# A change to a kernel

A Trainium2 kernel in raw Bass. Each change is traced through the code before it is run; then its result is given, and at the end why.

## The inputs

From the reference program:

~~~python
kernel_name = 'mk_vit_tower_cls_d4_tok_img768_r4_821ad7'
~~~

The reference program's inputs, by name, type and shape:

~~~text
x: float32 [32, 3, 112, 112]
cls_tok: float32 [1, 1, 192]
L0_tok_ln_weight: float32 [3840]
L0_tok_ln_bias: float32 [3840]
L0_tok_proj_weight: float32 [192, 3840]
L0_tok_proj_bias: float32 [192]
L0_attn_A_log: float32 [192, 16]
L0_attn_D_param: float32 [192]
L0_attn_W_bc: float32 [192, 32]
L0_attn_W_dt: float32 [192, 48]
L0_attn_W_dtp: float32 [48, 192]
L0_attn_b_dt: float32 [192]
L0_attn_rms_scale: float32 [192]
L0_ffn_enc_w: float32 [192, 64]
L0_ffn_enc_b: float32 [64]
L0_ffn_sw_w: float32 [64, 8]
L0_ffn_sw_b: float32 [8]
L0_ffn_w1: float32 [8, 192, 64]
L0_ffn_b1: float32 [8, 64]
L0_ffn_w2: float32 [8, 64, 192]
L0_ffn_b2: float32 [8, 192]
L1_attn_Wq: float32 [192, 192]
L1_attn_bq: float32 [192]
L1_attn_Wk: float32 [192, 192]
L1_attn_bk: float32 [192]
L1_attn_Wv: float32 [192, 192]
L1_attn_bv: float32 [192]
L1_ffn_ln1_g: float32 [192]
L1_ffn_ln1_b: float32 [192]
L1_ffn_qkv_w: float32 [576, 192]
L1_ffn_proj_w: float32 [192, 192]
L1_ffn_proj_b: float32 [192]
L1_ffn_ln2_g: float32 [192]
L1_ffn_ln2_b: float32 [192]
L1_ffn_gate_w: float32 [8, 192]
L1_ffn_gate_b: float32 [8]
L1_ffn_w1: float32 [8, 768, 192]
L1_ffn_b1: float32 [8, 768]
L1_ffn_w2: float32 [8, 192, 768]
L1_ffn_b2: float32 [8, 192]
L2_attn_Wq: float32 [192, 192]
L2_attn_bq: float32 [192]
L2_attn_Wkv: float32 [192, 384]
L2_attn_bkv: float32 [384]
L2_attn_Wproj: float32 [192, 192]
L2_attn_bproj: float32 [192]
L2_attn_scale: float32 [1, 12, 1, 1]
L2_ffn_w_router: float32 [192, 8]
L2_ffn_wi: float32 [8, 192, 768]
L2_ffn_wo: float32 [8, 768, 192]
L3_attn_g_mamba: float32 [192]
L3_attn_w_in: float32 [192, 768]
L3_attn_conv_w: float32 [384, 4]
L3_attn_conv_b: float32 [384]
L3_attn_w_xproj: float32 [384, 33]
L3_attn_w_dt: float32 [1, 384]
L3_attn_b_dt: float32 [384]
L3_attn_A_log: float32 [384, 16]
L3_attn_D_skip: float32 [384]
L3_attn_w_out: float32 [384, 192]
L3_attn_g_moe: float32 [192]
L3_attn_w_router: float32 [192, 8]
L3_attn_g_exp: float32 [8, 192]
L3_attn_w1: float32 [8, 192, 768]
L3_attn_w3: float32 [8, 192, 768]
L3_attn_w2: float32 [8, 768, 192]
L3_ffn_router_w: float32 [16, 192]
L3_ffn_w1: float32 [16, 768, 192]
L3_ffn_v1: float32 [16, 768, 192]
L3_ffn_w2: float32 [16, 192, 768]
~~~

## The kernel

This version passes the check below. Parts that the changes do not touch are left out, as marked.

~~~python
import math
from contextlib import ExitStack, contextmanager
import numpy as np
import concourse.bass as bass
from concourse import mybir
F32 = mybir.dt.float32
BF16 = mybir.dt.bfloat16
ALU = mybir.AluOpType
ACT = mybir.ActivationFunctionType
AX = mybir.AxisListType
IMAGES, SEQ, DIM = 32, 50, 192
TOKENS = IMAGES * SEQ
TILE = 2 * SEQ
TILES = TOKENS // TILE
HALF = DIM // 2
CHUNK = 4 * TILE
CHUNKS = TOKENS // CHUNK
PATCH, CHANNELS, SHIFTS, GRID = 16, 3, 5, 7
# ... lines 19 to 26 left out
LINE = DIM + REST
class Steps:
    def __init__(self, engine, sem):
        self.engine, self.sem, self.done, self.offset = engine, sem, 0, None
# ... lines 31 to 34 left out
    def enter(self, index, per):
        self.per, self.start, self.offset = per, self.done, index * per
        return self
    def leave(self, count):
        assert self.done - self.start == self.per, (self.done - self.start, self.per)
        self.done, self.offset = self.start + count * self.per, None
# ... lines 41 to 46 left out
        self.xT = sb("xT", [128, 2, TOKENS + 2 * TILE])
        self.bank = [stack.enter_context(nc.psum_tensor(f"bank{i}", [128, 512], F32)) for i in range(8)]
        self.old, self.theirs, self.new, self.mine = ExitStack(), [], ExitStack(), []
        self.loaded = self.sem("constants_loaded", lasting=True)
        self.passed = self.sem("passed", lasting=True)
# ... lines 52 to 55 left out
        for name, (at, shape) in where.items():
            self.w[name] = columns_of(self.consts, at, shape)
    def sbuf(self, name, shape, stack=None, dtype=F32):
        self.tensors += 1
        return (stack or self.stack).enter_context(self.nc.sbuf_tensor(f"{name}_{self.tensors}", shape, dtype))
    def sem(self, name, lasting=False):
        self.sems += 1
        stack = self.stack if lasting else self.new
        sem = stack.enter_context(self.nc.semaphore(f"{name}_{self.sems}"))
        if not lasting:
            self.mine.append(sem)
        return sem
# ... lines 68 to 72 left out
                def _(sp):
                    for sem in self.theirs:
                        sp.sem_clear(sem)
# ... lines 76 to 83 left out
def flat(ap):
    return ap.rearrange("p a b -> p (a b)")
def embed(t):
    nc = t.nc
    DEPTH = 4
    with ExitStack() as st:
# ... lines 90 to 105 left out
        step, var_done, root_done = t.sem("step"), t.sem("var_done"), t.sem("root_done")
# ... lines 107 to 109 left out
        with t.block() as block:
            @block.sync
            def _(sp):
# ... lines 113 to 117 left out
                for n in range(TILES):
                    if n == DEPTH:
                        sp.wait_ge(rows_done, 1)
                        for image in range(2):
                            sp.dma_start(rows[SEQ * image:SEQ * image + 1, 1, :], args["cls"][0]).then_inc(cls_in, 16)
# ... lines 123 to 131 left out
            def _(dve):
# ... lines 133 to 162 left out
                def scale(g):
# ... lines 164 to 219 left out
def normalise(t, src, eps, *, keep=None, centred=True, gain=None, bias=None, feature_major=True, wide=False):
    nc = t.nc
    DEPTH = 4
    with ExitStack() as st:
# ... lines 224 to 226 left out
        xs = t.sbuf("xs", [TILE, DEPTH, LINE if wide else DIM], st)
        bn_done, mv_done, step = t.sem("bn_done"), t.sem("mv_done"), t.sem("step")
# ... lines 229 to 231 left out
        with t.block() as block:
            @block.vector
            def _(dve):
                one = Steps(dve, step)
                with dve.Fori(0, TILES // 4) as i:
                    for u in range(4):
                        nc.vector.bn_stats(bn[:, bass.ds(4 * i + u, 1), :],
                                           src[:, bass.ds(4 * i + u, 1), :]).then_inc(bn_done, 1)
# ... lines 240 to 251 left out
                with dve.Fori(0, TILES // DEPTH) as i:
                    for u in range(DEPTH):
# ... lines 254 to 258 left out
                        if wide:
                            nc.vector.tensor_scalar(xs[:, u:u + 1, DIM:LINE], src[:, at, 128:DIM], mv[:, at, 0:1], sd[:, 2, at],
                                                    ALU.subtract, ALU.mult)
                        if centred:
                            nc.vector.tensor_scalar(xs[:, u:u + 1, 0:DIM], src[:, at, :], mv[:, at, 0:1], sd[:, 2, at],
                                                    ALU.subtract, ALU.mult).then_inc(scaled, 1)
                        else:
                            nc.vector.tensor_scalar(xs[:, u:u + 1, :], src[:, at, :], sd[:, 2, at], None,
                                                    ALU.mult).then_inc(scaled, 1)
            @block.gpsimd
            def _(pool):
                if keep is not None:
                    pool.sem_inc(kept, DEPTH)
                    with pool.Fori(0, TILES // DEPTH) as i:
                        for u in range(DEPTH):
                            pool.wait_ge(scaled, DEPTH * i + u + 1)
                            pool.sem_inc(t.passed, 1)
                            nc.gpsimd.tensor_copy(keep[:, bass.ds(DEPTH * i + u, 1), :], xs[:, u:u + 1, :]).then_inc(kept, 1)
            @block.scalar
            def _(act):
                act.wait_ge(var_done, 1)
                nc.scalar.activation(sd[:, 1, :], sd[:, 0, :], ACT.Sqrt).then_inc(root_done, 1)
                if feature_major:
                    act.sem_inc(copied, DEPTH)
                    with act.Fori(0, TILES // DEPTH) as i:
                        for u in range(DEPTH):
                            act.wait_ge(turned, DEPTH * (i + 1) + u + 1)
                            at = bass.ds(TILE * (DEPTH * i + u), TILE)
                            parts = 128 if wide else HALF
                            from_psum = t.bank[u][0:parts, 0:2 * TILE].rearrange("p (k n) -> p k n", k=2)
                            if gain is None:
                                act.sem_inc(t.passed, 1)
                                nc.scalar.activation(t.xT[0:parts, :, at], from_psum, ACT.Identity).then_inc(copied, 1)
                            else:
                                for k in range(2):
                                    act.sem_inc(t.passed, 1)
                                    last = nc.scalar.activation(
                                        t.xT[0:HALF, k:k + 1, at], from_psum[:, k:k + 1, :], ACT.Identity,
                                        scale=gain[0:HALF, k:k + 1], bias=bias[0:HALF, k:k + 1] if bias is not None else 0.0)
                                last.then_inc(copied, 1)
            @block.tensor
            def _(pe):
                if feature_major:
                    pe.sem_inc(turned, DEPTH)
                    with pe.Fori(0, TILES // DEPTH) as i:
                        for u in range(DEPTH):
                            pe.wait_ge(scaled, DEPTH * i + u + 1)
                            pe.wait_ge(copied, DEPTH * i + u + 1)
                            for k in range(2):
                                part = 128 if wide else HALF
# ... lines 309 to 363 stand in the diff
    with ExitStack() as inner:
        rest = t.sbuf("rest", [2 * STATES, TOKENS], inner)
        part = t.sbuf("part", [2 * STATES, TOKENS], inner, BF16)
        step = t.sem("step")
        with t.block() as block:
            @block.vector
            def _(dve):
                one = Steps(dve, step)
                nc.vector.tensor_copy(select[:], t.w["select"][:])
                nc.vector.tensor_copy(select_pair[:], t.w["select"].rearrange("p (a b) -> p a b", b=2).unsqueeze(3)
                                      .to_broadcast([6 * STATES, STATES, 2, REST]))
                one(nc.vector.tensor_copy(thirds[0:2 * STATES, :], bc[0:2 * STATES, :]))
                one(nc.vector.tensor_tensor(rest[:], bc[0:2 * STATES, :], thirds[0:2 * STATES, :], ALU.subtract))
                one(nc.vector.tensor_copy(part[:], rest[:]))
                nc.vector.tensor_copy(thirds[2 * STATES:4 * STATES, :], part[:])
                one(nc.vector.tensor_tensor(rest[:], rest[:], part[:], ALU.subtract))
# ... lines 380 to 384 left out
def bilinear_scan(t, u, rate, coef, bc, direct, gain, y):
# ... lines 386 to 389 left out
    with ExitStack() as st:
        thirds = t.sbuf("thirds", [6 * STATES, TOKENS], st, BF16)
        select = t.sbuf("select", [6 * STATES, 2 * STATES], st, BF16)
        select_pair = t.sbuf("select_pair", [6 * STATES, STATES, 2, REST], st, BF16)
        split_thirds(t, bc, thirds, select, select_pair)
# ... lines 395 to 403 left out
        with t.block() as block:
            @block.tensor
            def _(pe):
                pe.sem_inc(summed, SLOTS)
                pe.wait_ge(fold_done, 1)
                with pe.Fori(0, CHUNKS) as c:
                    at = bass.ds(CHUNK * c, CHUNK)
# ... lines 411 to 417 left out
                    def spread_b(j):
                        pe.wait_ge(w2_done, c * jobs + j - 1 + SLOTS)
                        pe.sem_inc(t.passed, 1)
                        spread_row(bankB[j % 2], j, 0).then_inc(b_spread, 1)
                    def spread_c(j):
                        pe.wait_ge(g_done, c * jobs + j - 1 + SLOTS)
                        pe.sem_inc(t.passed, 1)
# ... lines 425 to 442 left out
            def _(act):
# ... lines 444 to 447 left out
                with act.Fori(0, CHUNKS) as c:
                    at = bass.ds(CHUNK * c, CHUNK)
                    def logarithm(j):
                        act.wait_ge(r_done, c * jobs + j + 1)
                        act.sem_inc(t.passed, 1)
                        nc.scalar.activation(den[:, j % SLOTS, :], rate[:, group(j), at], ACT.Ln,
                                             scale=coef[:, j:j + 1], bias=1.0).then_inc(den_done, 1)
                    def invert(j):
# ... lines 456 to 458 left out
                        nc.scalar.activation(r[:, j % SLOTS, :], den[:, j % SLOTS, :], ACT.Exp, scale=-1.0).then_inc(r_done, 1)
                    def decay(j):
# ... lines 461 to 463 left out
                        nc.scalar.activation(per_image(decays[j % DECAYS]), per_image(r[:, j % SLOTS, :]),
                                             ACT.Identity, scale=2.0, bias=w["minus_one"]).then_inc(a_done, 1)
# ... lines 466 to 473 left out
            def _(pool):
                pool.sem_inc(w1_done, SLOTS)
                with pool.Fori(0, CHUNKS) as c:
                    at = bass.ds(CHUNK * c, CHUNK)
                    for j in range(jobs):
                        pool.wait_ge(r_done, c * jobs + j + 1 + SLOTS)
                        pool.wait_ge(w2_done, c * jobs + j + 1)
                        pool.sem_inc(t.passed, 1)
                        nc.gpsimd.tensor_tensor(w1[:, j % SLOTS, :], u[:, group(j), at], r[:, j % SLOTS, :],
                                                ALU.mult).then_inc(w1_done, 1)
# ... lines 484 to 521 left out
def scan(t, u, rate, coef, bc, direct, gain, y, bilinear):
    nc = t.nc
    parts, groups = u.shape[0], u.shape[1]
# ... lines 525 to 527 left out
    with ExitStack() as st:
        thirds = t.sbuf("thirds", [6 * STATES, TOKENS], st, BF16)
        select = t.sbuf("select", [6 * STATES, 2 * STATES], st, BF16)
        with ExitStack() as inner:
            rest = t.sbuf("rest", [2 * STATES, TOKENS], inner)
            part = t.sbuf("part", [2 * STATES, TOKENS], inner, BF16)
            step = t.sem("step")
            with t.block() as block:
                @block.vector
                def _(dve):
                    one = Steps(dve, step)
                    nc.vector.tensor_copy(select[:], t.w["select"][:])
                    one(nc.vector.tensor_copy(thirds[0:2 * STATES, :], bc[0:2 * STATES, :]))
                    one(nc.vector.tensor_tensor(rest[:], bc[0:2 * STATES, :], thirds[0:2 * STATES, :], ALU.subtract))
                    one(nc.vector.tensor_copy(part[:], rest[:]))
                    nc.vector.tensor_copy(thirds[2 * STATES:4 * STATES, :], part[:])
                    one(nc.vector.tensor_tensor(rest[:], rest[:], part[:], ALU.subtract))
                    nc.vector.tensor_copy(thirds[4 * STATES:6 * STATES, :], rest[:])
# ... lines 546 to 560 left out
        with t.block() as block:
            @block.tensor
            def _(pe):
                pe.sem_inc(summed, SLOTS)
                with pe.Fori(0, CHUNKS) as c:
# ... lines 566 to 576 left out
                    def spread_b(n):
                        if bilinear:
                            pe.wait_ge(w2_done, c * jobs + (n - 1) * groups + SLOTS)
                        else:
                            pe.wait_ge(b_copied, c * STATES + n + 2)
                        pe.sem_inc(t.passed, 1)
                        spread_row(bankB[n % len(bankB)], n).then_inc(b_spread, 1)
                    spread_b(0)
                    for n in range(STATES):
                        if n + 1 < STATES:
                            spread_b(n + 1)
                        pe.wait_ge(g_done, c * jobs + (n - 1) * groups + SLOTS)
# ... lines 589 to 596 left out
            def _(act):
# ... lines 598 to 603 left out
                with act.Fori(0, CHUNKS) as c:
                    at = bass.ds(CHUNK * c, CHUNK)
                    def logarithm(j):
# ... lines 607 to 609 left out
                        nc.scalar.activation(den[:, j % SLOTS, :], rate[:, g, at], ACT.Ln,
                                             scale=coef[:, g, n:n + 1], bias=1.0).then_inc(den_done, 1)
# ... lines 612 to 712 left out
def add_back(t, y, dst, weights=None, widths=None, ones_row=False):
    nc = t.nc
    parts, groups = y.shape[0], y.shape[1]
# ... lines 716 to 721 left out
            def _(pool):
                if ones_row:
                    nc.gpsimd.memset(t.xT[HALF:HALF + 1, :, 0:TOKENS], 1.0)
            @block.scalar
            def _(act):
                with act.Fori(0, TILES // 2) as i:
                    for v in range(2):
                        act.wait_ge(turned, 2 * i + v + 1)
                        act.sem_inc(t.passed, 1)
                        nc.scalar.activation(ys[:, v], y[:, :, bass.ds(TILE * (2 * i + v), TILE)],
                                             ACT.Identity).then_inc(staged, 1)
# ... lines 733 to 748 left out
            def _(dve):
                dve.sem_inc(added, 2)
                with dve.Fori(0, TILES // 2) as i:
                    for v in range(2):
                        dve.wait_ge(turned, 2 * i + v + 3)
                        tile = dst[:, bass.ds(2 * i + v, 1), :]
                        nc.vector.tensor_tensor(tile, tile, t.bank[v][0:TILE, 0:DIM].unsqueeze(1), ALU.add).then_inc(added, 1)
# ... lines 756 to 758 left out
def layer0_mixer(t):
    nc, w = t.nc, t.w
    normalise(t, t.h, 1e-5, wide=True)
    with ExitStack() as st:
        bc = t.sbuf("bc", [2 * STATES, TOKENS], st)
        rate = t.sbuf("rate", [128, 2, TOKENS], st)
        u = t.sbuf("u", [128, 2, TOKENS], st)
        coef = t.sbuf("coef", [128, JOBS0], st)
        with ExitStack() as inner:
            low = t.sbuf("low", [RANK, TOKENS], inner)
            mag, e, w_, ln, d, inv = (t.sbuf(n, [128, 2, 2, CHUNK], inner) for n in ("mag", "e", "w_", "ln", "d", "inv"))
# ... lines 770 to 777 left out
            steps = range(CHUNKS + 3)
            live = lambda c: 0 <= c < CHUNKS
            with t.block() as block:
# ... lines 781 to 808 left out
                def _(act):
                    nc.scalar.preload_act_table_set("natural_log_exp_and_others")
                    nc.scalar.activation(coef[:], w["L0_A_job"], ACT.Exp).then_inc(coef_done, 1)
                    for n in steps:
# ... lines 813 to 820 left out
                        if live(n):
# ... lines 822 to 824 left out
                            for k in range(2):
                                nc.scalar.activation(mag[:, n % 2, k, :], bank_up[n % 2][k][:, 0:CHUNK], ACT.Abs,
                                                     bias=w["L0_b_dt"][:, k:k + 1]).then_inc(mag_done, 1)
# ... lines 828 to 856 left out
                def _(pool):
                    for k in range(2):
                        xk = t.xT[:, k, 0:TOKENS].rearrange("p (b t) -> p b t", t=SEQ)
                        uk = u[:, k, :].rearrange("p (b t) -> p b t", t=SEQ)
                        nc.gpsimd.tensor_tensor(uk[:, :, 1:SEQ], xk[:, :, 1:SEQ], xk[:, :, 0:SEQ - 1], ALU.add).then_inc(summed, 1)
                        nc.gpsimd.tensor_copy(uk[:, :, 0:1], xk[:, :, 0:1]).then_inc(summed, 1)
# ... lines 863 to 916 left out
        multiplied, shifted, exp_done, step = t.sem("multiplied"), t.sem("shifted"), t.sem("exp_done"), t.sem("step")
# ... lines 918 to 921 left out
            def _(pe):
                for i in range(TILES):
                    for k in range(len(gate)):
                        last = nc.tensor.matmul(t.bank[0][0:TILE, experts * i:experts * (i + 1)], lhs(i, k), gate[k],
                                                start=(k == 0), stop=(k == len(gate) - 1))
                last.then_inc(multiplied, 1)
            @block.scalar
            def _(act):
                act.wait_ge(shifted, 1)
                nc.scalar.activation(ex[:], own[:], ACT.Exp).then_inc(exp_done, 1)
# ... lines 932 to 968 left out
        def _(pe):
            for i in range(TILES):
                nc.tensor.transpose(t.bank[i // 4][0:n, TILE * (i % 4):TILE * (i % 4 + 1)], src[:, i, :],
                                    t.w["ident"][0:TILE, 0:TILE]).then_inc(turned, 1)
        @block.scalar
        def _(act):
            for c in range(CHUNKS):
                act.wait_ge(turned, 4 * c + 4)
                nc.scalar.activation(dst[:, CHUNK * c:CHUNK * (c + 1)], t.bank[c][0:n, 0:CHUNK], ACT.Identity)
# ... lines 978 to 987 left out
        up = t.sbuf("up", [128, L0_GROUPS, CHUNK], st)
# ... lines 989 to 992 left out
            def _(dve):
                nc.vector.memset(code[L0_CODE:L0_CODE + 1, :], 1.0).then_inc(ones_done, 1)
            @block.tensor
            def _(pe):
                for c in range(CHUNKS):
                    at = slice(CHUNK * c, CHUNK * (c + 1))
                    nc.tensor.matmul(t.bank[c][0:L0_CODE, 0:CHUNK], w["L0_enc"][:, 0, :], t.xT[0:HALF + 1, 0, at], start=True, stop=False)
                    nc.tensor.matmul(t.bank[c][0:L0_CODE, 0:CHUNK], w["L0_enc"][0:HALF, 1, :], t.xT[0:HALF, 1, at],
                                     start=False, stop=True).then_inc(encoded, 1)
            @block.scalar
            def _(act):
                for c in range(CHUNKS):
                    act.wait_ge(encoded, c + 1)
                    nc.scalar.activation(code[0:L0_CODE, CHUNK * c:CHUNK * (c + 1)], t.bank[c][0:L0_CODE, 0:CHUNK],
                                         ACT.Identity).then_inc(code_done, 1)
# ... lines 1008 to 1011 left out
            def _(dve):
                nc.vector.tensor_tensor(mask[:], mask[:], prob[:].unsqueeze(2).to_broadcast([TILE, TILES, L0_EXPERTS]),
                                        ALU.mult).then_inc(masked, 1)
# ... lines 1015 to 1017 left out
        G = L0_GROUPS
# ... lines 1019 to 1043 left out
            def _(act):
                act.sem_inc(act_done, G)
                nc.scalar.preload_act_table(ACT.Gelu)
                with act.Fori(0, CHUNKS) as c:
                    for m in range(G):
                        act.wait_ge(up_done, c * G + m + 1)
                        act.wait_ge(pick_done, c * G + m + 1)
                        nc.scalar.activation(up[:, m, :], t.bank[m][:, 0:CHUNK], ACT.Gelu,
                                             bias=w["L0_b1"][:, m:m + 1]).then_inc(act_done, 1)
# ... lines 1053 to 1080 left out
        staged, projected, qk_done, v_done, scored, masked, low_done, exp_done, turned, pT_done, out_done, inv_done, added = (
            t.sem(n) for n in ("staged", "projected", "qk_done", "v_done", "scored", "masked", "low_done", "exp_done",
                               "turned", "pT_done", "out_done", "inv_done", "added"))
# ... lines 1084 to 1086 left out
            def _(pool):
                with pool.Fori(0, TILES // 2) as i:
                    for u in range(2):
                        pool.wait_ge(projected, 2 * i + u + 1)
                        pool.sem_inc(t.passed, 1)
                        nc.gpsimd.tensor_copy(x[:, u], t.xT[0:HALF + 1, :, bass.ds(TILE * (2 * i + u), TILE)]).then_inc(staged, 1)
# ... lines 1093 to 1392 left out
BLOCK = 256
# ... lines 1394 to 1407 left out
            def _(pool):
                nc.gpsimd.memset(zeros[:], 0.0).then_inc(zeros_done, 1)
            @block.sync
            def _(sp):
                sp.wait_ge(zeros_done, 1)
                sp.dma_start(t.sums[TOKENS:TOKENS + SPARE].rearrange("(s p) d -> p s d", p=128), zeros[:]).then_inc(zeroed, 16)
                sp.wait_ge(zeroed, 16)
def experts(t, name, src, dst, masks, share, count, func, gated, norm=None, own_gain=False, out=None):
# ... lines 1416 to 1422 left out
    EXTRA_AT = DOWN_AT + M * DIM
# ... lines 1424 to 1426 left out
    with ExitStack() as st:
# ... lines 1428 to 1444 left out
        xT = t.sbuf("xTblock", [128, 2, 2, BLOCK], st)
# ... lines 1446 to 1450 left out
        taken_done, ranked, step = t.sem("taken_done"), t.sem("ranked"), t.sem("step")
# ... lines 1452 to 1462 left out
        with t.block() as block:
# ... lines 1464 to 1521 left out
                nc.tensor.matmul(rank, w["before"], flat(taken[:]), start=True, stop=True)
# ... lines 1523 to 1588 left out
            def _(act):
# ... lines 1590 to 1597 left out
                def take_xT(v, b):
                    act.wait_ge(turned, b + 1)
                    if own_gain:
                        scale, shift = [wt[:, v, EXTRA_AT + k:EXTRA_AT + k + 1] for k in range(2)], [0.0, 0.0]
                    elif norm is not None:
                        scale, shift = [norm[:, k:k + 1] for k in range(2)], [norm[:, 2 + k:3 + k] for k in range(2)]
# ... lines 1604 to 1606 left out
                    for k in range(2):
                        last = nc.scalar.activation(xT[:, v, k, :], bankX[:, BLOCK * k:BLOCK * (k + 1)], ACT.Identity,
                                                    scale=scale[k], bias=shift[k])
# ... lines 1610 to 1616 left out
                with act.Fori(0, B // 2) as i:
                    for v in range(2):
                        b = 2 * i + v
                        for p in range(PAIRS):
# ... lines 1621 to 1625 left out
                            else:
                                act.wait_ge(down, b * M + 2 * p + 2)
                                for bank, m in ((first, 2 * p), (second, 2 * p + 1)):
                                    last = nc.scalar.activation(hid[:, m, :], bank[:, 0:BLOCK], func,
                                                                bias=wt[:, v, EXTRA_AT + m:EXTRA_AT + m + 1])
# ... lines 1631 to 1635 left out
            def _(dve):
# ... lines 1637 to 1691 left out
                with dve.Fori(0, B // 2) as i:
                    for v in range(2):
# ... lines 1694 to 1703 left out
                        nc.vector.tensor_tensor(shares[:, 1 - v], x[:, 1 - v, :, LINE:ROW],
                                                own[:, bass.ds(b + 1, 1), :].to_broadcast([128, SUBS, E]), ALU.mult).then_inc(shared, 1)
# ... lines 1706 to 1717 left out
def add_into(t, dst, src):
    nc = t.nc
    done = t.sem("added_into")
    with t.block() as block:
        @block.vector
        def _(dve):
            nc.vector.tensor_tensor(flat(dst[:]), flat(dst[:]), flat(src[:]), ALU.add).then_inc(done, 1)
# ... lines 1725 to 1745 left out
def layer2_ffn(t):
# ... lines 1747 to 1750 left out
    with ExitStack() as st:
        combine = t.sbuf("combine", [128, E // 2, TOKENS], st)
        taken = t.sbuf("taken", [HALF, 2, E, GROUPS2, SLOTS2], st)
        with ExitStack() as inner:
# ... lines 1755 to 1758 left out
            ranked, step, slots_done = t.sem("ranked"), t.sem("step"), t.sem("slots_done")
# ... lines 1760 to 1763 left out
                def _(pe):
                    for j in range(2):
                        for par in range(2):
                            ahead = [(0, 0), (0, 1), (1, 0), (1, 1)][0:2 * j + par]
                            terms = [(w["before"], view(m[j], par))] + [(w["all"], view(m[a], b)) for a, b in ahead]
                            for n, (lhs, rhs) in enumerate(terms):
                                last = nc.tensor.matmul(rank(2 * j + par).rearrange("p (g e) -> p g e", e=E), lhs[:, 0:TILE], rhs,
                                                        start=(n == 0), stop=(n == len(terms) - 1))
                    last.then_inc(ranked, 1)
# ... lines 1773 to 1785 left out
            xs = t.sbuf("xs2", [TILE, 2, DIM], inner)
# ... lines 1787 to 1791 left out
            with t.block() as block:
# ... lines 1793 to 1809 left out
                def _(pool):
                    with pool.Fori(0, GROUPS2) as g:
                        pool.wait_ge(filled, g + 1)
                        pool.sem_inc(t.passed, 1)
                        nc.gpsimd.tensor_copy(xs[:], t.x[:, bass.ds(2 * g, 2), :]).then_inc(staged, 1)
# ... lines 1815 to 1836 left out
                def _(act):
                    act.sem_inc(taken_done, 1)
                    act.sem_inc(combine_done, 2)
                    with act.Fori(0, GROUPS2) as g:
                        for k in range(2):
                            act.wait_ge(filled, g + 2)
                            act.sem_inc(t.passed, 1)
                            nc.scalar.activation(taken[:, k, :, bass.ds(g, 1), :].rearrange("p e g c -> p e (g c)"),
                                                 t.bank[k][0:HALF, :].rearrange("p (e c) -> p e c", e=E), ACT.Identity).then_inc(taken_done, 1)
                        for u in range(2):
                            act.wait_ge(turned, 2 * g + u + 3)
                            act.sem_inc(t.passed, 1)
                            nc.scalar.activation(combine[:, :, bass.ds(TILE * (2 * g + u), TILE)],
                                                 t.bank[2 + u][:, 0:4 * TILE].rearrange("p (b n) -> p b n", n=TILE),
                                                 ACT.Identity).then_inc(combine_done, 1)
        given = t.sbuf("given", [128, E // 2, GROUPS2, DIM], st)
        inner = ExitStack()
# ... lines 1854 to 1858 left out
        with t.block() as block:
            @block.sync
            def _(sp):
                for v in range(2):
                    sp.dma_start(wu[:, v], t.args["L2_up"][v]).then_inc(loaded[v], 16)
                    sp.dma_start(wd[:, v], t.args["L2_down"][v]).then_inc(loaded[v], 16)
                with sp.Fori(0, E // 2 - 1) as i:
                    for v in range(2):
                        sp.wait_ge(used[v], i + 1)
                        at = bass.ds(2 * i + v + 2, 1)
                        sp.dma_start(wu[:, v], t.args["L2_up"][at].rearrange("a p k m -> (a p) k m")).then_inc(loaded[v], 16)
                        sp.dma_start(wd[:, v], t.args["L2_down"][at].rearrange("a p m d -> (a p) m d")).then_inc(loaded[v], 16)
            @block.tensor
            def _(pe):
                pe.sem_inc(down, 2 * PAIRS2)
                with pe.Fori(0, E // 2) as i:
                    for v in range(2):
                        e = 2 * i + v
                        pe.wait_ge(loaded[v], 32 * i + 32)
                        for m_ in range(M):
                            pe.wait_ge(hid_done, M * e + m_ + 1)
                            for k in range(2):
                                last = nc.tensor.matmul(t.bank[m_ % 2][:, :], wu[:, v, k, 128 * m_:128 * (m_ + 1)],
                                                        taken[:, k, bass.ds(e, 1), :, :].rearrange("p a g c -> p (a g c)"),
# ... lines 1883 to 1906 left out
            def _(dve):
                dve.sem_inc(given_done, 2 * PAIRS2)
                with dve.Fori(0, E // 2) as i:
                    for v in range(2):
                        rows = slice(SLOTS2 * v, SLOTS2 * (v + 1))
                        for p in range(PAIRS2):
                            dve.wait_ge(down, PAIRS2 * (2 * i + v) + p + 1 + 2 * PAIRS2)
                            for b in range(2):
                                dve.sem_inc(t.passed, 1)
                                nc.vector.tensor_copy(given[rows, bass.ds(i, 1), 2 * p + b:2 * p + b + 1, :]
                                                      .rearrange("p a g d -> p (a g) d"),
                                                      t.bank[2 + p][SLOTS2 * b:SLOTS2 * (b + 1), 0:DIM].unsqueeze(1)).then_inc(given_done, 1)
        inner.close()
        add_back(t, combine, t.h, lambda b, i: given[:, b, bass.ds(i, 1), :])
INNER = 2 * DIM
TAPS = 4
def layer3_mixer(t):
    nc, w = t.nc, t.w
    G = INNER // 128
    normalise(t, t.h, 1e-5, keep=t.x, feature_major=False)
    normalise(t, t.x, 1e-6, centred=False, gain=w["L3_g"])
    with ExitStack() as st:
        xc, sz, rate, u = (t.sbuf(n, [128, G, TOKENS], st) for n in ("xc", "sz", "rate3", "u3"))
# ... lines 1930 to 2013 stand in the diff
            @block.vector
            def _(dve):
                nc.vector.tensor_tensor(flat(xc[:]), flat(xc[:]), flat(sz[:]), ALU.mult)
        add_back(t, xc, t.x, lambda g, i: w["L3_out"][:, g, :])
    with ExitStack() as st:
        plain = t.sbuf("plain", [TILE, TILES, DIM], st)
        picked = [t.sbuf(f"pick{j}", [TILE, TILES, 8], st) for j in range(2)]
        normalise(t, t.x, 1e-6, keep=plain, centred=False)
        gate = t.sbuf("gate3", [HALF, 2, 8], st)
        share = t.sbuf("share3", [TILE, TILES, 8], st)
        whole = t.sbuf("whole", [TILE, TILES], st)
        with t.block() as block:
            @block.vector
            def _(dve):
                for k in range(2):
                    nc.vector.tensor_scalar(gate[:, k, :], w["L3_router"][:, k, :], w["L3_g_moe"][:, k:k + 1], None, ALU.mult)
        route(t, xT_tile(t, HALF), gates(t, gate, HALF), 8, 2, masks=picked, weights=share)
        summed = t.sem("summed")
        with t.block() as block:
            @block.vector
            def _(dve):
                nc.vector.tensor_reduce(whole[:], share[:], AX.X, ALU.add).then_inc(summed, 1)
                dve.wait_ge(summed, 1)
                with dve.Fori(0, TILES // 4) as i:
                    for v in range(4):
                        at = bass.ds(4 * i + v, 1)
                        nc.vector.scalar_tensor_tensor(t.h[:, at, :], t.x[:, at, :], whole[:, at], t.h[:, at, :], ALU.mult, ALU.add)
        experts(t, "L3m", plain, t.h, picked, share, 8, ACT.Silu, gated=True, own_gain=True)
def layer3_ffn(t, out):
    normalise(t, t.h, 1e-5, keep=t.x)
    with ExitStack() as st:
# ... lines 2045 to 2047 left out
        experts(t, "L3f", t.x, t.h, picked, share, 16, ACT.Silu, gated=True, out=out)
def tower(nc, args, out, where):
    with ExitStack() as stack:
# ... lines 2051 to 2061 left out
def halves(w, bias=None):
# ... lines 2063 to 2068 left out
def columns(v, parts=HALF):
# ... lines 2070 to 2086 left out
def windows():
    inner = range(PATCH)
# ... lines 2089 to 2092 left out
def layout(inputs):
# ... lines 2094 to 2108 left out
    for s, (dy, dx) in enumerate(READS):
        ys, xs = y - dy, x - dx
# ... lines 2111 to 2189 left out
    where, at = {}, 0
# ... lines 2191 to 2195 left out
    for name, (at, shape) in where.items():
# ... lines 2197 to 2208 left out
~~~

## The check

Each version is built for the chip and then run in the instruction-level simulator with its race detector on. The run must end, and the outputs must be finite and agree with the reference within bounds. A version can fail by a data race, a semaphore race, a deadlock, NaN or inf, wrong values, a read of memory that it has not written, or a refusal by the build. The simulator fills memory that was never written with NaN and refuses most reads of bytes that still belong to an earlier tile. The race detector takes semaphore waits and drains, with what follows from them, as order. Queue order serves between TensorE's matmuls and transposes, except in the row-tile case below; on another engine it does not order a compute instruction's write after an earlier compute instruction's read, whatever the distance. It also counts as data races, when nothing orders them, two engines on one PSUM bank and 32-partition quadrant, reads included; two matmuls from different row tiles of one tiling mode into one bank and quadrant; and two Pool instructions in which different Q7 cores both read or both write the same 16 partitions, the cores being counted from each operand's start partition. A wait on an engine's compute instruction covers its earlier compute instructions. Most reads of SBUF or PSUM bytes last written under another tensor's name are refused, padding included.

## Change 1, to the kernel above

~~~diff
--- before.py
+++ after.py
@@ -309,55 +309,6 @@
                                 last = nc.tensor.transpose(t.bank[u][0:part, TILE * k:TILE * (k + 1)],
                                                            xs[:, u, part * k:part * (k + 1)], ident[0:TILE, 0:TILE])
                             last.then_inc(turned, 1)
-def softplus(t, z):
-    nc = t.nc
-    SPAN = 2 * TILE
-    SPANS = TOKENS // SPAN
-    parts, groups = z.shape[0], z.shape[1]
-    with ExitStack() as st:
-        e, w, l, d = (t.sbuf(n, [parts, 2, groups, SPAN], st) for n in ("sp_e", "sp_w", "sp_ln", "sp_d"))
-        abs_done, exp_done, w_done, ln_done = t.sem("abs_done"), t.sem("exp_done"), t.sem("w_done"), t.sem("ln_done")
-        inv_done, step, merged, out_done = t.sem("inv_done"), t.sem("step"), t.sem("merged"), t.sem("out_done")
-        with t.block() as block:
-            @block.scalar
-            def _(act):
-                def exponential(c):
-                    act.wait_ge(out_done, c + 1)
-                    at = slice(SPAN * c, SPAN * (c + 1))
-                    nc.scalar.activation(d[:, c % 2], z[:, :, at], ACT.Abs).then_inc(abs_done, 1)
-                    act.wait_ge(abs_done, c + 1)
-                    nc.scalar.activation(e[:, c % 2], d[:, c % 2], ACT.Exp, scale=-1.0).then_inc(exp_done, 1)
-                nc.scalar.preload_act_table_set("natural_log_exp_and_others")
-                exponential(0)
-                for c in range(SPANS):
-                    if c + 1 < SPANS:
-                        exponential(c + 1)
-                    act.wait_ge(w_done, c + 1)
-                    nc.scalar.activation(l[:, c % 2], w[:, c % 2], ACT.Ln).then_inc(ln_done, 1)
-                    act.wait_ge(ln_done, c + 1)
-                    act.wait_ge(step, 2 * c + 1)
-                    nc.scalar.activation(w[:, c % 2], l[:, c % 2], ACT.Exp, scale=-1.0).then_inc(inv_done, 1)
-            @block.vector
-            def _(dve):
-                def widen(c):
-                    dve.wait_ge(exp_done, c + 1)
-                    v = c % 2
-                    nc.vector.tensor_scalar(w[:, v], e[:, v], 1.0, None, ALU.add).then_inc(w_done, 1)
-                    dve.wait_ge(w_done, c + 1)
-                    nc.vector.scalar_tensor_tensor(d[:, v], w[:, v], -1.0, e[:, v], ALU.add, ALU.subtract).then_inc(step, 1)
-                dve.sem_inc(out_done, 2)
-                widen(0)
-                for c in range(SPANS):
-                    v = c % 2
-                    zc = z[:, :, SPAN * c:SPAN * (c + 1)]
-                    dve.wait_ge(inv_done, c + 1)
-                    nc.vector.tensor_tensor(d[:, v], d[:, v], w[:, v], ALU.mult).then_inc(step, 1)
-                    if c + 1 < SPANS:
-                        widen(c + 1)
-                    dve.wait_ge(step, 2 * c + 2)
-                    nc.vector.tensor_tensor(l[:, v], l[:, v], d[:, v], ALU.subtract).then_inc(merged, 1)
-                    dve.wait_ge(merged, c + 1)
-                    nc.vector.scalar_tensor_tensor(zc, zc, 0.0, l[:, v], ALU.max, ALU.add).then_inc(out_done, 1)
 STATES = 16
 def split_thirds(t, bc, thirds, select, select_pair):
     nc = t.nc
@@ -1930,84 +1881,149 @@
         bc = t.sbuf("bc3", [2 * STATES + 1, TOKENS], st)
         coef = t.sbuf("coef3", [128, G, STATES], st)
         with ExitStack() as inner:
-            xs, cv = t.sbuf("xs3", [128, G, CHUNK], inner), t.sbuf("cv", [128, G, CHUNK], inner)
-            up, xs_done, conv_step, conv_done, xc_done, mixed, bc_done, stepped, rate_done = (
-                t.sem(n) for n in ("up", "xs_done", "conv_step", "conv_done", "xc_done", "mixed", "bc_done", "stepped", "rate_done"))
+            xs, cv = t.sbuf("xs3", [128, 2, G, CHUNK], inner), t.sbuf("cv", [128, G, CHUNK], inner)
+            e, w_ = (t.sbuf(n, [128, 2, G, CHUNK], inner) for n in ("e3", "w3_"))
+            ln, d = (t.sbuf(n, [128, G, CHUNK], inner) for n in ("ln3", "d3"))
+            names = ("up", "gates_up", "xs_done", "sz_done", "conv_step", "conv_done", "xc_done", "mixed", "bc_done", "stepped",
+                     "mag_done", "exp_done", "max_done", "w_done", "d_done", "ln_done", "inv_done", "scaled_d", "merged", "soft", "coef_done")
+            (up, gates_up, xs_done, sz_done, conv_step, conv_done, xc_done, mixed, bc_done, stepped,
+             mag_done, exp_done, max_done, w_done, d_done, ln_done, inv_done, scaled_d, merged, soft, coef_done) = (t.sem(n) for n in names)
+            bank_x, bank_z, bank_mix = t.bank[0:G], t.bank[G:2 * G], t.bank[6]
+            at = lambda c: slice(CHUNK * c, CHUNK * (c + 1))
+            live = lambda c: 0 <= c < CHUNKS
+            steps = range(CHUNKS + 2)
             with t.block() as block:
                 @block.tensor
                 def _(pe):
-                    pe.sem_inc(rate_done, G)
-                    with pe.Fori(0, CHUNKS) as c:
-                        at = bass.ds(CHUNK * c, CHUNK)
-                        pe.wait_ge(rate_done, G * c + G)
-                        for m in range(2 * G):
-                            for k in range(2):
-                                last = nc.tensor.matmul(t.bank[m][:, 0:CHUNK], w["L3_in"][:, k, 128 * m:128 * (m + 1)],
-                                                        t.xT[0:HALF, k, at], start=(k == 0), stop=(k == 1))
-                            last.then_inc(up, 1)
-                        pe.wait_ge(xc_done, c + 1)
-                        for g in range(G):
-                            last = nc.tensor.matmul(t.bank[6][0:2 * STATES + 1, 0:CHUNK], w["L3_xproj"][:, g, :], xc[:, g, at],
-                                                    start=(g == 0), stop=(g == G - 1))
-                        last.then_inc(mixed, 1)
-                        pe.wait_ge(bc_done, c + 1)
-                        pe.sem_inc(t.passed, 1)
-                        for g in range(G):
-                            last = nc.tensor.matmul(t.bank[(7, 0, 1)[g]][:, 0:CHUNK], w["L3_dt"][:, 128 * g:128 * (g + 1)], bc[:, at],
-                                                    start=True, stop=True)
-                        last.then_inc(stepped, 1)
+                    for n in steps:
+                        if live(n):
+                            for g in range(G):
+                                if n:
+                                    pe.wait_ge(xs_done, G * (n - 1) + g + 1)
+                                for k in range(2):
+                                    last = nc.tensor.matmul(bank_x[g][:, 0:CHUNK], w["L3_in"][:, k, 128 * g:128 * (g + 1)],
+                                                            t.xT[0:HALF, k, at(n)], start=(k == 0), stop=(k == 1))
+                                last.then_inc(up, 1)
+                            for g in range(G):
+                                if n >= 2:
+                                    pe.wait_ge(max_done, G * (n - 2) + g + 1)
+                                elif n == 1:
+                                    pe.wait_ge(sz_done, g + 1)
+                                for k in range(2):
+                                    last = nc.tensor.matmul(bank_z[g][:, 0:CHUNK], w["L3_in"][:, k, INNER + 128 * g:INNER + 128 * (g + 1)],
+                                                            t.xT[0:HALF, k, at(n)], start=(k == 0), stop=(k == 1))
+                                last.then_inc(gates_up, 1)
+                        c = n - 1
+                        if live(c):
+                            pe.wait_ge(xc_done, c + 1)
+                            if c:
+                                pe.wait_ge(bc_done, c)
+                            for g in range(G):
+                                last = nc.tensor.matmul(bank_mix[0:2 * STATES + 1, 0:CHUNK], w["L3_xproj"][:, g, :], xc[:, g, at(c)],
+                                                        start=(g == 0), stop=(g == G - 1))
+                            last.then_inc(mixed, 1)
+                            pe.wait_ge(bc_done, c + 1)
+                            for g in range(G):
+                                pe.wait_ge(sz_done, G * min(n, CHUNKS - 1) + g + 1)
+                                if not live(n):
+                                    pe.wait_ge(max_done, G * (c - 1) + g + 1)
+                                nc.tensor.matmul(bank_z[g][:, 0:CHUNK], w["L3_dt"][:, 128 * g:128 * (g + 1)], bc[:, at(c)],
+                                                 start=True, stop=True).then_inc(stepped, 1)
                 @block.scalar
                 def _(act):
-                    nc.scalar.preload_act_table(ACT.Silu)
-                    with act.Fori(0, CHUNKS) as c:
-                        at = bass.ds(CHUNK * c, CHUNK)
-                        for g in range(G):
-                            act.wait_ge(up, 2 * G * c + g + 1)
-                            nc.scalar.activation(xs[:, g, :], t.bank[g][:, 0:CHUNK], ACT.Identity).then_inc(xs_done, 1)
-                        for g in range(G):
-                            act.wait_ge(up, 2 * G * c + G + g + 1)
-                            act.sem_inc(t.passed, 1)
-                            nc.scalar.activation(sz[:, g, at], t.bank[G + g][:, 0:CHUNK], ACT.Silu)
-                        act.wait_ge(conv_done, G * c + G)
-                        act.sem_inc(t.passed, 1)
-                        nc.scalar.activation(xc[:, :, at], cv[:], ACT.Silu).then_inc(xc_done, 1)
-                        act.wait_ge(mixed, c + 1)
-                        act.sem_inc(t.passed, 1)
-                        nc.scalar.activation(bc[:, at], t.bank[6][0:2 * STATES + 1, 0:CHUNK], ACT.Identity).then_inc(bc_done, 1)
+                    for n in steps:
+                        c, b = n - 1, n - 2
+                        if live(n) or live(c):
+                            nc.scalar.preload_act_table(ACT.Silu)
+                        if live(n):
+                            for g in range(G):
+                                act.wait_ge(up, G * n + g + 1)
+                                if n >= 2:
+                                    act.wait_ge(conv_done, G * (n - 2) + g + 1)
+                                nc.scalar.activation(xs[:, n % 2, g, :], bank_x[g][:, 0:CHUNK], ACT.Identity).then_inc(xs_done, 1)
+                        if live(c):
+                            act.wait_ge(conv_done, G * c + G)
+                            nc.scalar.activation(xc[:, :, at(c)], cv[:], ACT.Silu).then_inc(xc_done, 1)
+                        if live(n):
+                            for g in range(G):
+                                act.wait_ge(gates_up, G * n + g + 1)
+                                nc.scalar.activation(sz[:, g, at(n)], bank_z[g][:, 0:CHUNK], ACT.Silu).then_inc(sz_done, 1)
+                        if live(c):
+                            act.wait_ge(mixed, c + 1)
+                            nc.scalar.activation(bc[:, at(c)], bank_mix[0:2 * STATES + 1, 0:CHUNK], ACT.Identity).then_inc(bc_done, 1)
+                        if live(c) or live(b):
+                            nc.scalar.preload_act_table_set("natural_log_exp_and_others")
+                        if n == 1:
+                            nc.scalar.activation(coef[:], w["L3_A_log"], ACT.Exp).then_inc(coef_done, 1)
+                        if live(b):
+                            act.wait_ge(w_done, b + 1)
+                            if b:
+                                act.wait_ge(soft, b)
+                            nc.scalar.activation(ln[:], w_[:, b % 2], ACT.Ln).then_inc(ln_done, 1)
+                        if live(c):
+                            for g in range(G):
+                                act.wait_ge(stepped, G * c + g + 1)
+                                if c >= 2 and g == 0:
+                                    act.wait_ge(d_done, c - 1)
+                                nc.scalar.activation(e[:, c % 2, g, :], bank_z[g][:, 0:CHUNK], ACT.Abs, bias=w["L3_b_dt"][:, g:g + 1]).then_inc(mag_done, 1)
+                        if live(b):
+                            act.wait_ge(ln_done, b + 1)
+                            act.wait_ge(d_done, b + 1)
+                            nc.scalar.activation(w_[:, b % 2], ln[:], ACT.Exp, scale=-1.0).then_inc(inv_done, 1)
+                        if live(c):
+                            act.wait_ge(mag_done, G * c + G)
+                            nc.scalar.activation(e[:, c % 2], e[:, c % 2], ACT.Exp, scale=-1.0).then_inc(exp_done, 1)
+                @block.gpsimd
+                def _(pool):
+                    for c in range(CHUNKS):
+                        pool.wait_ge(soft, c + 1)
+                        nc.gpsimd.tensor_tensor(u[:, :, at(c)], rate[:, :, at(c)], xc[:, :, at(c)], ALU.mult)
                 @block.vector
                 def _(dve):
                     one = Steps(dve, conv_step)
-                    with dve.Fori(0, CHUNKS) as c:
-                        one.enter(c, (TAPS - 1) * G)
-                        at = bass.ds(CHUNK * c, CHUNK)
-                        for g in range(G):
-                            dve.wait_ge(xs_done, G * c + g + 1)
-                            x_ = xs[:, g, :].rearrange("p (b t) -> p b t", t=SEQ)
-                            y_ = cv[:, g, :].rearrange("p (b t) -> p b t", t=SEQ)
-                            tap = lambda k: w["L3_conv"][:, g, k:k + 1]
-                            one(nc.vector.tensor_scalar(cv[:, g, :], xs[:, g, :], tap(TAPS - 1), w["L3_conv_b"][:, g:g + 1], ALU.mult, ALU.add))
-                            for back in range(1, TAPS):
-                                ins = nc.vector.scalar_tensor_tensor(y_[:, :, back:], x_[:, :, 0:SEQ - back], tap(TAPS - 1 - back),
-                                                                     y_[:, :, back:], ALU.mult, ALU.add)
-                                if back < TAPS - 1:
-                                    one(ins)
-                                else:
-                                    ins.then_inc(conv_done, 1)
-                        dve.wait_ge(stepped, c + 1)
-                        for g in range(G):
-                            nc.vector.tensor_scalar(rate[:, g, at], t.bank[(7, 0, 1)[g]][:, 0:CHUNK], w["L3_b_dt"][:, g:g + 1], None,
-                                                    ALU.add).then_inc(rate_done, 1)
-                    one.leave(CHUNKS)
-            softplus(t, rate)
-            exp_done = t.sem("exp_done")
-            with t.block() as block:
-                @block.scalar
-                def _(act):
-                    nc.scalar.activation(coef[:], w["L3_A_log"][:], ACT.Exp).then_inc(exp_done, 1)
-                @block.vector
-                def _(dve):
-                    nc.vector.tensor_tensor(flat(u[:]), flat(rate[:]), flat(xc[:]), ALU.mult)
-                    dve.wait_ge(exp_done, 1)
+                    for n in steps:
+                        c, b = n - 1, n - 2
+                        if live(n):
+                            for g in range(G):
+                                dve.wait_ge(xs_done, G * n + g + 1)
+                                if n:
+                                    dve.wait_ge(xc_done, n)
+                                x_ = xs[:, n % 2, g, :].rearrange("p (b t) -> p b t", t=SEQ)
+                                y_ = cv[:, g, :].rearrange("p (b t) -> p b t", t=SEQ)
+                                tap = lambda k: w["L3_conv"][:, g, k:k + 1]
+                                one(nc.vector.tensor_scalar(cv[:, g, :], xs[:, n % 2, g, :], tap(TAPS - 1), w["L3_conv_b"][:, g:g + 1], ALU.mult, ALU.add))
+                                for back in range(1, TAPS):
+                                    ins = nc.vector.scalar_tensor_tensor(y_[:, :, back:], x_[:, :, 0:SEQ - back], tap(TAPS - 1 - back),
+                                                                         y_[:, :, back:], ALU.mult, ALU.add)
+                                    if back < TAPS - 1:
+                                        one(ins)
+                                    else:
+                                        ins.then_inc(conv_done, 1)
+                        if live(b):
+                            dve.wait_ge(inv_done, b + 1)
+                            nc.vector.tensor_tensor(d[:], d[:], w_[:, b % 2], ALU.mult).then_inc(scaled_d, 1)
+                        if live(c):
+                            dve.wait_ge(mag_done, G * c + G)
+                            for g in range(G):
+                                nc.vector.tensor_scalar(rate[:, g, at(c)], bank_z[g][:, 0:CHUNK], w["L3_b_dt"][:, g:g + 1], 0.0,
+                                                        ALU.add, ALU.max).then_inc(max_done, 1)
+                        if live(b):
+                            dve.wait_ge(scaled_d, b + 1)
+                            nc.vector.tensor_tensor(ln[:], ln[:], d[:], ALU.subtract).then_inc(merged, 1)
+                        if live(c):
+                            dve.wait_ge(exp_done, c + 1)
+                            if c >= 2:
+                                dve.wait_ge(scaled_d, c - 1)
+                            nc.vector.tensor_scalar(w_[:, c % 2], e[:, c % 2], 1.0, None, ALU.add).then_inc(w_done, 1)
+                        if live(b):
+                            dve.wait_ge(merged, b + 1)
+                            nc.vector.tensor_tensor(rate[:, :, at(b)], rate[:, :, at(b)], ln[:], ALU.add).then_inc(soft, 1)
+                        if live(c):
+                            dve.wait_ge(w_done, c + 1)
+                            if c:
+                                dve.wait_ge(merged, c)
+                            nc.vector.scalar_tensor_tensor(d[:], w_[:, c % 2], -1.0, e[:, c % 2], ALU.add, ALU.subtract).then_inc(d_done, 1)
+                    dve.wait_ge(coef_done, 1)
                     nc.vector.tensor_scalar(coef[:], coef[:], -1.0, None, ALU.mult)
         scan(t, u, rate, coef, bc, xc, w["L3_D"], xc, bilinear=False)
         with t.block() as block:
~~~

### Trace

1. Hunks in order.
   - Hunk 1 deletes `softplus`, with its four SBUF tensors, eight semaphores and one block.
   - Hunk 2, allocation: `xs` gains two slots; `e`, `w_` (two slots), `ln`, `d` are new; there are 21 semaphores. `bank_x` is banks 0-2, `bank_z` 3-5, `bank_mix` 6.
   - PE: static six-step loop. The dt matmuls move from banks (7, 0, 1) to `bank_z`.
   - ACT: Silu work, then ln/exp work, per step; `coef` Exp at `n == 1`.
   - Pool: new; writes `u` per chunk.
   - DVE: convolution, softplus pieces, the `coef` sign. The old softplus call and the trailing block go.

2. Constants: DIM 192, INNER 384, G = 3, CHUNK = 400, CHUNKS = 4, so n = 0..5, with c = n-1 and b = n-2. The `names` tuple holds 10 + 11 = 21 entries, and the 21 targets are in the same order. `at` is now a lambda and every use in the new code calls it.

3. Is there space? Old inner peak per partition: `xs` 4800 + `cv` 4800 + four softplus tensors of 4800 = 28800 B. New: 9600 + 4800 + 9600 + 9600 + 4800 + 4800 = 43200 B. Growth is 14400 B. Around it stand xc, sz, rate, u (76800 B), bc 6400, xT 14400, and further tensors whose sizes are not printed, the constants among them. The total cannot be formed; the printed part is about 141 KB against roughly 208 KiB. It remains a modest risk.

4. Does anything still call `softplus`? No printed line does. Lines 1093-1392 are left out.

5. `bank_x`: PE at n ≥ 1 waits `xs_done, G*(n-1)+g+1`, so for n=1, g=0 it waits for 1, the ACT read of that bank. ACT reads after `up, G*n+g+1`. This bank has no other user.

6. `bank_z` carries two products alternately. For g = 0:
   - n=0: gate matmul, no wait; ACT sz(0) takes it to `sz_done` 1.
   - n=1: gate matmul waits `sz_done` 1; dt(0) waits `sz_done, 3*1+0+1` = 4, which is sz(1).
   - n=2: gate matmul waits `max_done` 1, the DVE read of dt(0); dt(1) waits `sz_done` 7.
   - n=4: no gate matmul; dt(3) waits `sz_done` 3*3+1 = 10 and `max_done` 3*2+1 = 7, the read of dt(2).
   Every reuse follows the last reader.

7. Can ACT Abs and DVE max read one bank together? DVE first does `dve.wait_ge(mag_done, G * c + G)`, so all three Abs reads have ended. The next ACT read of that bank, sz(n+1), waits `gates_up`, whose matmul waited for `max_done` (for n+1=4 there is none, and Abs(3) waits for `stepped`, behind `max_done` 7). No collision. Row tiles: K is 96 for the gates and 33 for dt, both starting at partition 0, and a PE wait on a reader lies between them.

8. `bank_mix`: `xproj(c)` waits `bc_done, c`; ACT reads after `mixed`. dt(c) reads `bc[:, at(c)]` after `bc_done, c + 1`.

9. Deadlock, run by steps.
   - n=0: PE supplies banks; ACT xs(0), sz(0); DVE conv(0) needs only `xs_done` 1..3.
   - n=1: PE needs xs(0), sz(0). ACT xs(1), then xc(0) on `conv_done` 3, sz(1), bc(0) on `mixed` 1; PE gets `xc_done` 1 before that. dt(0) needs bc(0), sz(1), both before ACT's Abs(0). DVE conv(1) needs xs(1), xc(0); then max(0), w(0), d(0).
   - n=2: PE gates(2) need max(0), which DVE does in step 1 after Abs(0). ACT ln(0) needs w(0); Abs(1) needs dt(1); inv(0) needs d(0), DVE's last of step 1. DVE scaled(0) waits inv(0), which ACT issues after Abs(1) and without needing DVE's step 2. DVE max(1) frees what PE needs at n=3.
   - n=3: Abs(2) needs `d_done` 1, ln(1) needs `soft` 1; both are in DVE step 2.
   - n=4: xc(3) needs `conv_done` 12, from DVE step 3.
   - n=5: ln(3), inv(3), scaled(3), merged(3), soft(3).
   No cycle appears.

10. `xs` and `cv`. xs(n) overwrites slot n%2 after `conv_done, G*(n-2)+g+1`, the last tap on that slot and g. The first write into `cv` at n waits `xc_done, n`, and ACT waited `conv_done` 3n before that read, so DVE's older taps are covered too. Within a g the taps go through `one`, whose body is left out; elsewhere it serves dependent DVE chains without `enter`, as in `split_thirds`.

11. `e`, two slots. Abs(c) writes after `d_done, c - 1` for c ≥ 2, that is d(c-2), the last reader; g = 1, 2 follow that same wait. In-place Exp waits `mag_done` 3c+3. DVE w(c) waits `exp_done, c + 1`.

12. `w_`, two slots. w(c) waits `scaled_d, c - 1`, the last reader of c-2. ln(b) reads after `w_done, b + 1`. inv(b) overwrites after `ln_done` and `d_done, b + 1`, both readers of w. scaled(b) waits `inv_done`.

13. `d` and `ln` have one slot; is that enough? d(c) is written at the end of step c+1, scaled and merged at step c+2 before d(c+1), which waits `merged, c`+1 in its own numbering. At n=2: scaled(0), merged(0), then d(1) after `merged` 1. scaled(0) sees d(0) because ACT's inv(0) waited `d_done` 1. ln(b) waits `soft, b`, i.e. soft(b-1), the last reader of `ln`; merged(b) follows inv(b), ACT's reader.

14. `rate`: max(b) at step b+1, soft(b) at b+2. No direct wait on `max_done` stands on DVE, which matters since the Trainium skill says the DVE drain does not make a same-engine read-after-write safe. `dve.wait_ge(merged, b + 1)` waits on a later DVE instruction, which covers the earlier one.

15. Pool: `soft, c + 1` covers `rate`. Is xc(c) covered, without a wait on `xc_done`? soft(c) follows inv(c) on ACT, queued after xc(c), so yes. SBUF only, all from partition 0, so each core keeps its own partitions.

16. Values. DVE forms max(z+b, 0) and ACT forms |z+b|, since an ACTIVATE applies its bias before the function. ln(w) - ((w-1)-e)/w is then added: the same correction as the removed code, computed before the bias had reached `rate`. Silu is preloaded before each Silu group, the ln/exp set before Ln, Exp, Abs; Identity serves in both. At n=5 only the second set is needed.

17. `coef`: Exp by ACT at n=1, `coef_done`, then DVE's in-place sign after `dve.wait_ge(coef_done, 1)`. Each semaphore has one incrementing engine, so no wait can be met by mixed increments.

18. Weighing. No fault was found. The riskiest access is the dt matmul into `bank_z`, shared with the gates and two readers; `pe.wait_ge(sz_done, ...)` and `pe.wait_ge(max_done, G * (n - 2) + g + 1)` close it. What remains is the 14400 B growth and unprinted callers. The forecast is a pass.

Verdict before the run: it passes the check (chance of passing: 87 in 100).

### Result

The version passed the check.

## Why change 1 passed

A near version failed with a data race:

~~~text
PsumBankConflict: PSUM bank conflict (core 0): PE WRITE(bank3) and the earlier Activation READ(bank3) both use PSUM bank 3, partitions 0-31, and nothing orders them: the earlier instruction is Activation instruction #1240 and engine PE is only synchronized with Activation instructions through #1239.
Prior Instruction I-9804 : ACT Activation wait:S[gates_up_307]>=1 out=[dt.float32@sz_197_set:[[4800, 128], [1, 400]]] in=[dt.float32@bank3_set:[[512, 128], [1, 400]], 0, 1, 0] func=ActivationFunctionType.Silu  update:S[sz_done_309]++1
[cut]
~~~

From that version to this one:

~~~diff
--- before.py
+++ after.py
@@ -1908,4 +1908,6 @@
                                 if n >= 2:
                                     pe.wait_ge(max_done, G * (n - 2) + g + 1)
+                                elif n == 1:
+                                    pe.wait_ge(sz_done, g + 1)
                                 for k in range(2):
                                     last = nc.tensor.matmul(bank_z[g][:, 0:CHUNK], w["L3_in"][:, k, INNER + 128 * g:INNER + 128 * (g + 1)],
~~~

The place most easily broken is `bank_z`, banks 3-5, which holds the gate product of chunk n and then the dt product of chunk n-1. At n = 0 the gate matmul waits for nothing, and ACT reads the result with `nc.scalar.activation(sz[:, g, at(n)], bank_z[g][:, 0:CHUNK], ACT.Silu)`. At n = 1 no dt product has been drained, so no `max_done` wait exists yet, and only `elif n == 1: pe.wait_ge(sz_done, g + 1)` orders the second gate matmul after that read.

The near version lacks those two lines. Its message names PE writing bank3 and an earlier Activation READ of bank3: a Silu waiting `gates_up` >= 1, with PE synchronized only through #1239 while the Silu is #1240. PE's last wait on ACT there is `xs_done` 3, whose Identity ACT issues ahead of the Silu, so #1239 is likely that Identity.

Later reuse is ordered by `max_done`, by `sz_done` before each dt matmul, and at n = 4 by `max_done` 7. The rule is that two engines on one PSUM bank and quadrant need an order between them; the checker's message and the Trainium skill's PSUM page agree, and the page adds that the chip raises an error there rather than stalling. No chip run was made.

The trace in hindsight. The forecast was right. Step 6 decided it: it ran the gate matmul at n = 1 to `sz_done` 1, the wait the near version lacks.

Step 9 is false in "both are in DVE step 2": `d_done` 1 is d(0), issued at n = 1; only `soft` 1 comes at n = 2. The order still holds.

Step 16 is false in "computed before the bias had reached `rate`": d(c) is issued after max(c), which adds the bias into `rate`, and the removed code ran after the bias add too.

The pass settles the space doubt of step 3 and the unprinted callers of step 4. Step 10 rested on the left-out body of `Steps`, and its "the taps go through `one`" is not true of the last tap of each g, which increments `conv_done` instead; the taps before it do go through `one`.

To carry over. When a PSUM bank is shared by two products in a software pipeline, check the first reuse by hand: the steady-state wait may name a reader that does not exist yet, and then, unless an earlier wait already covers the reader that does, the first reuse needs its own wait on it.
